# A change to a kernel

A Trainium2 kernel in raw Bass. Each change is traced through the code before it is run; then its result is given, and at the end why.

## The inputs

From the reference program:

~~~python
kernel_name = 'mk_vit_tower_d2_tok_img1024_r4_7f2948'
~~~

The reference program's inputs, by name, type and shape:

~~~text
x: float32 [8, 3, 256, 256]
L0_tok_scharr: float32 [2, 1, 3, 3]
L0_attn_w_qkv: float32 [256, 768]
L0_attn_b_qkv: float32 [768]
L0_attn_w_proj: float32 [256, 256]
L0_attn_b_proj: float32 [256]
L0_ffn_weight: float32 [256, 256]
L1_attn_W_qkv: float32 [768, 256]
L1_attn_b_qkv: float32 [768]
L1_attn_W_proj: float32 [256, 256]
L1_attn_b_proj: float32 [256]
L1_attn_proj_mat: float32 [64, 16]
L1_ffn_clip_x: float32 [1]
L1_ffn_clip_down: float32 [1]
L1_ffn_w_gate: float32 [704, 256]
L1_ffn_w_up: float32 [704, 256]
L1_ffn_w_down: float32 [256, 704]
~~~

## The kernel

This version passes the check below. Parts that the changes do not touch are left out, as marked.

~~~python
from contextlib import ExitStack
import concourse.bass as bass
from concourse import mybir
F32 = mybir.dt.float32
BF16 = mybir.dt.bfloat16
ALU = mybir.AluOpType
ACT = mybir.ActivationFunctionType
AX = mybir.AxisListType
RMAX = bass.bass_isa.ReduceOp.max
RADD = bass.bass_isa.ReduceOp.add
P = 128
IMG, CH, S, D = 8, 3, 256, 256
T = S // P
KC = D // P
NH, HD = 16, 16
NF = 64
VW = 32
SLOTS = NH * VW // P
HID = 704
MC = (HID + P - 1) // P
HLAST = HID - (MC - 1) * P
PARTS = 3
PRODUCTS = 6
STACK = PRODUCTS * HD
AUG = STACK + PARTS
GROUPS = 8
CT = 4
CHUNKS = IMG * T // CT
CTOK = CT * P
GRAY = (0.2989, 0.587, 0.114)
LN_EPS, TERN_EPS, FEAT_EPS, DEN_EPS = 1e-5, 1e-5, 1e-4, 1e-6
QMAX = 127.0
ROUND = 1.5 * 2.0 ** 23
N_STACK, N_COLS, N_MROW = (16 * 12, 16 * 6), 16 * 5, (16, 16 * 2)
STRIP = 32
STRIPS = S // STRIP
CONV_ROWS = 3 * STRIP + 6
ROWS_OF_PART = ((0, 3, 5), (1, 4), (2,))
KEY_ROWS_OF_PART = ((0, 1, 2), (3, 4), (5,))
PLACE = {"edges": 4, "turn0": 1, "q0": 1, "k0": 0, "v0": 1, "max0": 0, "heads0": 0,
         "proj0": 0, "turn1": 0, "ternary": 0, "turn2": 1, "q1": 0, "k1": 1, "v1": 0,
         "max1": 0, "kv": 1, "kv_turned": 1, "heads1": 1, "proj1": 1}
def later(b):
    return not (isinstance(b, int) and b == 0)
def present(i):
    return {k: not isinstance(i, int) or 0 <= i + k < IMG for k in range(-5, 6)}
def run_steps(engine, step, behind, ahead):
    for i in range(-ahead, behind + 1):
        step(i)
    with engine.Fori(behind + 1, IMG - ahead) as i:
        step(i)
    for i in range(IMG - ahead, IMG + behind):
        step(i)
def first(b):
    return isinstance(b, int) and b == 0
class Buffer:
    def __init__(self, tensor):
        self.tensor, self.note = tensor, None
# ... lines 59 to 64 left out
    def next_step(self):
        if self.note:
            s, p, k, ago = self.note
            self.note = (s, p, k, ago + 1)
def build(nc, x, scharr, w0, b0, wp0, bp0, wt, w1, b1, wp1, bp1, pm, clip_x, clip_d, wg, wu, wd, out):
    with ExitStack() as ctx:
        def sb(name, shape, dt=F32):
            return ctx.enter_context(nc.sbuf_tensor(name, shape, dt))
# ... lines 73 to 88 left out
def per_image_layers(nc, x, scharr, w0, b0, wp0, bp0, wt, w1, b1, wp1, bp1, pm, clip_x, clip_d, wg, wu, wd,
                     hall, xall, ident, identb, ones, small, stat, wT, wdT, scale, dcols, sig, xmaxs):
    with ExitStack() as ctx:
        def sb(name, shape, dt=F32):
            return ctx.enter_context(nc.sbuf_tensor(name, shape, dt))
        def psum(name, shape, dt=F32):
            return ctx.enter_context(nc.psum_tensor(name, shape, dt))
        def sem(name):
            return ctx.enter_context(nc.semaphore(name))
        def sems(name, n):
            return [sem(f"{name}{i}") for i in range(n)]
# ... lines 100 to 116 left out
        padded = nc.dram_tensor("padded_gray", (S + 2, D + 2), F32, kind="Internal").ap()
# ... lines 118 to 130 left out
        qs0 = sb("qs0", [AUG, NH, S], BF16)
# ... lines 132 to 170 left out
        def place(name):
            return places[PLACE[name]]
# ... lines 173 to 226 left out
        mrow_in = sems("mrow_in", 2)
        st_ps = sem("st_ps")
        exp_done = sem("exp_done")
        pv_done = sem("pv_done")
# ... lines 231 to 254 left out
        N_CONST, N_TAPS, N_QKV, N_SQUARE, N_MISC, N_PMS = 16, 16 * 7, 16 * 3, (16 * 3, 16 * 2), 16 * 3, 16 * 6
        BANDS = 6
        @block.sync
        def _(sp):
            def load(dst, src, s):
                sp.dma_start(dst, src).then_inc(s, 16)
            def load_column(dst, src, s):
                sp.dma_start(dst, src, allow_slow_non_contiguous=True).then_inc(s, 16)
            def load_x(b):
                if later(b):
                    sp.wait_ge(gray_done, b * 2)
                sp.dma_start(xin[:], x[b].rearrange("c (t p) w -> p (c t) w", p=P)).then_inc(x_in, 16)
            def write_padded(b):
                sp.wait_ge(gray_done, b * 2 + 2)
                sp.dma_start(padded[1:S + 1].rearrange("(t p) c -> p t c", p=P), gpad[:]).then_inc(padded_out, 16)
# ... lines 270 to 282 left out
            def stack0(qk, row, pi):
                dst = (qs0, ks0)[qk][row:STACK:PRODUCTS].rearrange("d (n c) s -> d n (c s)", c=2)
                sp.dma_start(dst, parts[0][:, pi, 2 * qk:2 * qk + 2, :].rearrange("p c s -> p (c s)")).then_inc(stack_in[0], 16)
            def stack1(row, pi):
                dst = qks1[row:STACK:PRODUCTS].rearrange("d n a c s -> d n (a c s)")
                sp.dma_start(dst, parts[1][:, pi].rearrange("p c s -> p (c s)")).then_inc(stack_in[1], 16)
# ... lines 289 to 308 left out
            def load_qkv(i, w, bq):
                load(wqkv[i][:], w.rearrange("(c p) n -> p c n", p=P), qkv_in[i])
                load_column(bqk[i][:], bq[0:2 * D].rearrange("(c p) -> p c", p=P), qkv_in[i])
                load(bv[i][:], bq[2 * D:3 * D].rearrange("(a n) -> a n", a=1).to_broadcast([P, D]), qkv_in[i])
            def load_square(i, wp, bp):
                load(wproj[i][:], wp.rearrange("(c p) n -> p c n", p=P), square_in[i])
                load(bproj[i][:], bp.rearrange("(a n) -> a n", a=1).to_broadcast([P, D]), square_in[i])
# ... lines 316 to 343 left out
            def step(i):
                here = present(i)
                if here[1]:
                    send_max(i + 1, 0)
                if here[0]:
                    for pi in range(PARTS):
                        stack_part(i, 1, pi)
                if here[3]:
                    write_padded(i + 3)
                    if first(i + 3):
                        read_columns(i + 3)
                        load_qkv(0, w0, b0)
                        load_x(i + 4)
                        rest_of_weights()
                    else:
                        read_columns(i + 3)
                if here[2]:
                    for pi in range(PARTS):
                        stack_part(i + 2, 0, pi)
                    if first(i + 2):
                        stack_projection()
                if here[3] and here[4] and not first(i + 3):
                    load_x(i + 4)
                if here[0]:
                    send_max(i, 1)
            run_steps(nc.sync, step, 0, 4)
        @block.gpsimd
        def _(pool):
# ... lines 372 to 406 left out
            def add_bias(b, L, tokens_done):
                pool.wait_ge(tokens_done, b + 1)
                if first(b):
                    pool.wait_ge(square_in[L], N_SQUARE[L])
                if later(b):
                    pool.wait_ge(h_add[L], b)
                g.tensor_tensor(hb[L][:], h[2 * L][:], bproj[L][:].unsqueeze(1).to_broadcast([P, T, D]),
                                ALU.add).then_inc(hb_done[L], 1)
            def ternary_mean():
                pool.wait_ge(tern_sum, 1)
                g.partition_all_reduce(stat[:, 5:6], stat[:, 4:5], P, RADD).then_inc(tern_mean, 1)
            def step(i):
                here = present(i)
                if here[0]:
                    add_bias(i, 0, h0_done)
                if here[-1]:
                    rstd_of(i - 1, 1)
                    rstd_of(i - 1, 2)
                if here[1]:
                    rstd_of(i + 1, 0)
                if here[-1]:
                    add_bias(i - 1, 1, h2_done)
                if here[-2]:
                    rstd_of(i - 2, 3)
                if here[1]:
                    if first(i + 1):
                        ternary_mean()
            run_steps(nc.gpsimd, step, 2, 1)
        @block.vector
        def _(dve):
# ... lines 437 to 455 left out
            def round_weights(k):
                w, q = ((wn[0], wq[0]), (wn[1], wq[1]), (wdn, wdq))[k]
                sc = (scale[0][:], scale[1][:], dscale[:])[k]
                n = KC if k == 2 else MC
                iv = winv[:, k * MC:k * MC + n]
                dve.wait_ge(w8_in[k], 16 if k == 2 else 32)
                if k == 0:
                    dve.wait_ge(w8_rows, 5)
                v.tensor_reduce(sc, w, AX.X, ALU.max, apply_absolute_value=True).then_inc(w8_scaled[k], 1)
                dve.wait_ge(w8_scaled[k], 1)
                v.tensor_scalar(sc, sc, 1.0 / QMAX, None, ALU.mult).then_inc(w8_scaled[k], 1)
                dve.wait_ge(w8_scaled[k], 2)
                v.reciprocal(iv, sc).then_inc(w8_scaled[k], 1)
                dve.wait_ge(w8_scaled[k], 3)
                for m in range(n):
                    v.tensor_scalar(w[:, m, :], w[:, m, :], iv[:, m:m + 1], ROUND, ALU.mult,
                                    ALU.add).then_inc(w8_scaled[k], 1)
                dve.wait_ge(w8_scaled[k], 3 + n)
                v.tensor_scalar(q, w, ROUND, None, ALU.subtract).then_inc(w8_round[k], 1)
                if k == 2:
                    for c in range(KC):
                        v.tensor_scalar(diag[:, c, :], ident[:], dscale[:, c:c + 1], None,
                                        ALU.mult).then_inc(w8_diag, 1)
            def gray(b):
                if first(b):
                    dve.wait_ge(pad_zeros, 1)
                if later(b):
                    dve.wait_ge(padded_out, b * 16)
                dve.wait_ge(gray_red_done, b + 1)
# ... lines 485 to 489 left out
            def tokens(b):
                if first(b):
                    dve.wait_ge(consts, N_CONST)
                dve.wait_ge(edge_abs, b + 1)
                if later(b):
                    dve.wait_ge(hb_done[0], b)
                v.tensor_tensor(h[0][:], edge[:, 0], edge[:, 1], ALU.add).then_inc(h0_done, 1)
            def tokens_of(b, k, t):
                return h[k][:, t, :] if k < 3 else hall[:, b, t * D:(t + 1) * D]
# ... lines 499 to 520 left out
            def values(b, L):
                if first(b):
                    dve.wait_ge(qkv_in[L], N_QKV)
                dve.wait_ge(qkv_ps[L], b * 3 + 3)
                src = place(f"v{L}").rearrange("p (t n e) -> p t n e", t=T, e=HD)
                bias = bv[L][:].rearrange("p (n e) -> p n e", e=HD).unsqueeze(1).to_broadcast([P, T, NH, HD])
                v.tensor_tensor(va[L][:, :, :, 0:HD], src, bias, ALU.add).then_inc(v_done[L], 1)
            def split_high(b, L):
                dve.wait_ge(high[L], b + 1)
                v.tensor_tensor(qkf[L][:], qkf[L][:], parts[L][:, 0], ALU.subtract).then_inc(rest[L], 1)
            def split_middle(b, L):
                dve.wait_ge(rest[L], b * 3 + 1)
                v.tensor_copy(parts[L][:, 1], qkf[L][:]).then_inc(rest[L], 1)
            def split_low(b, L):
                dve.wait_ge(rest[L], b * 3 + 2)
                v.tensor_tensor(parts[L][:, 2], qkf[L][:], parts[L][:, 1], ALU.subtract).then_inc(rest[L], 1)
            def split_max(b, L):
                n, per = msplit[L], (GROUPS, T)[L]
                dve.wait_ge(smax[L], b * per + per)
                v.tensor_copy(mpart[L][:, :, 0, :], negm[L][:]).then_inc(n, 1)
                dve.wait_ge(n, b * 4 + 1)
                v.tensor_tensor(mres[L][:], negm[L][:], mpart[L][:, :, 0, :], ALU.subtract).then_inc(n, 1)
                dve.wait_ge(n, b * 4 + 2)
                v.tensor_copy(mpart[L][:, :, 1, :], mres[L][:]).then_inc(n, 1)
                dve.wait_ge(n, b * 4 + 3)
                v.tensor_tensor(mpart[L][:, :, 2, :], mres[L][:], mpart[L][:, :, 1, :],
                                ALU.subtract).then_inc(n, 1)
            def score_max(b, groups):
                for g in groups:
                    t, n = g // 4, 4 * (g % 4)
                    dve.wait_ge(s_ps, b * GROUPS + (g + 1))
                    v.tensor_reduce(negm[0][:, t, n:n + 4],
                                    score[g % 2][:, :, :].rearrange("p a (b s) -> p (a b) s", b=2), AX.X,
                                    ALU.max, negate=True).then_inc(smax[0], 1)
            feats = [s[:, :, :].rearrange("p a (n f) -> p (a n) f", f=NF) for s in score]
            def query_max(b, t):
                dve.wait_ge(f_ps, b * 4 + (t + 1))
                v.tensor_reduce(negm[1][:, t, :], feats[t], AX.X, ALU.max, negate=True).then_inc(smax[1], 1)
# ... lines 559 to 565 left out
            def key_values(b):
                dve.wait_ge(kv_ps, b + 1)
                src = place("kv_turned")[:, 0:D].rearrange("p (q e) -> p q e", e=VW)
                for a in range(2):
                    rows = slice(NF * a, NF * a + NF)
                    v.tensor_copy(kvd[rows, :, a, :], src[rows]).then_inc(kv_done, 1)
            def normalise(b, L):
                dve.wait_ge(outb_ps[L], b + 1)
                if L == 0:
                    v.reciprocal(rec[L][:], o_view[:, :, :, HD]).then_inc(rec_done[L], 1)
                else:
                    v.tensor_scalar(den[:], o_view[:, :, :, HD], DEN_EPS, None, ALU.add).then_inc(den_done, 1)
                    dve.wait_ge(den_done, b + 1)
                    v.reciprocal(rec[L][:], den[:]).then_inc(rec_done[L], 1)
                dve.wait_ge(rec_done[L], b + 1)
                v.tensor_tensor(ao[:].rearrange("p t (n e) -> p t n e", e=HD), o_view[:, :, :, 0:HD],
                                rec[L][:].unsqueeze(3).to_broadcast([P, T, NH, HD]),
                                ALU.mult).then_inc(norm_done[L], 1)
            def residual(b, L):
                dve.wait_ge(hb_done[L], b + 1)
                dve.wait_ge(proj_ps[L], b + 1)
                dst = h[1][:] if L == 0 else hall[:, b, :].rearrange("p (t d) -> p t d", t=T)
                v.tensor_tensor(dst, place(f"proj{L}").rearrange("p (t d) -> p t d", t=T), hb[L][:], ALU.add).then_inc(h_add[L], 1)
            def ternary_residual(b):
                if later(b):
                    dve.wait_ge(hb_done[1], b)
                dve.wait_ge(ffn_ps, b + 1)
                v.tensor_tensor(h[2][:], place("ternary").rearrange("p (t d) -> p t d", t=T), h[1][:], ALU.add).then_inc(h2_done, 1)
            def scale_key_bias():
                dve.wait_ge(qkv_in[0], N_QKV)
                v.tensor_scalar(bqk[0][:, 2:4], bqk[0][:, 2:4], 0.25, None, ALU.mult).then_inc(bias_scaled, 1)
            def weights():
                dve.wait_ge(clip_exp, 1)
                v.tensor_scalar(clip[:], clip[:], 1.0, None, ALU.add).then_inc(clip_set, 1)
                dve.wait_ge(clip_set, 1)
                v.reciprocal(sig[:], clip[:]).then_inc(clip_set, 1)
                n = pm_split
                dve.wait_ge(misc_in, N_MISC)
                v.tensor_scalar(pmf[:], pmf[:], 0.5, None, ALU.mult).then_inc(n, 1)
                dve.wait_ge(n, 1)
                v.tensor_copy(pmp[:, 0, :], pmf[:]).then_inc(n, 1)
                dve.wait_ge(n, 2)
                v.tensor_tensor(pmr[:], pmf[:], pmp[:, 0, :], ALU.subtract).then_inc(n, 1)
                dve.wait_ge(n, 3)
                v.tensor_copy(pmp[:, 1, :], pmr[:]).then_inc(n, 1)
                dve.wait_ge(n, 4)
                v.tensor_tensor(pmp[:, 2, :], pmr[:], pmp[:, 1, :], ALU.subtract).then_inc(n, 1)
                dve.wait_ge(square_in[0], N_SQUARE[0])
                v.tensor_reduce(stat[:, 4:5], wtern[:], AX.XY, ALU.add,
                                apply_absolute_value=True).then_inc(tern_sum, 1)
                dve.wait_ge(tern_mean, 1)
                n = tern_set
                v.tensor_scalar(stat[:, 6:7], stat[:, 5:6], 1.0 / (D * D), TERN_EPS, ALU.mult, ALU.max).then_inc(n, 1)
                dve.wait_ge(n, 1)
                v.reciprocal(stat[:, 7:8], stat[:, 6:7]).then_inc(n, 1)
                dve.wait_ge(n, 2)
                v.tensor_scalar(wtern[:], wtern[:], stat[:, 7:8], ROUND, ALU.mult, ALU.add).then_inc(n, 1)
                dve.wait_ge(n, 3)
                v.tensor_scalar(wtern[:], wtern[:], ROUND, 1.0, ALU.subtract, ALU.min).then_inc(n, 1)
                dve.wait_ge(n, 4)
                v.tensor_scalar(wtern[:], wtern[:], -1.0, stat[:, 6:7], ALU.max, ALU.mult).then_inc(n, 1)
            def step(i):
                here = present(i)
                if here[-2]:
                    key_max(i - 2, 0)
                if here[-1]:
                    residual(i - 1, 0)
                if here[0]:
                    values(i, 0)
                if here[-1]:
                    norm_stats(i - 1, 1)
                if here[-2]:
                    key_max(i - 2, 1)
                if here[-1]:
                    norm_apply(i - 1, 1)
                if here[0]:
                    score_max(i, range(0, 4))
                if here[-1]:
                    ternary_residual(i - 1)
                if here[-2]:
                    key_values(i - 2)
                if here[-1]:
                    norm_stats(i - 1, 2)
                if here[0]:
                    score_max(i, (4,))
                if here[-1]:
                    norm_apply(i - 1, 2)
                if here[0]:
                    score_max(i, (5, 6, 7))
                    split_max(i, 0)
                if here[1]:
                    tokens(i + 1)
                    norm_stats(i + 1, 0)
                if here[-2]:
                    normalise(i - 2, 1)
                if here[-1]:
                    split_high(i - 1, 1)
                if here[1]:
                    norm_apply(i + 1, 0)
                    if first(i + 1):
                        empty_rows()
                        round_weights(0)
                if here[-1]:
                    split_middle(i - 1, 1)
                    split_low(i - 1, 1)
                if here[-2]:
                    residual(i - 2, 1)
                    norm_stats(i - 2, 3)
                    norm_apply(i - 2, 3)
                    largest(i - 2)
                if here[2]:
                    gray(i + 2)
                    if first(i + 2):
                        make_bands()
                        scale_key_bias()
                if here[-1]:
                    values(i - 1, 1)
                    query_max(i - 1, 0)
                    query_max(i - 1, 1)
                    split_max(i - 1, 1)
                if here[0]:
                    normalise(i, 0)
                if here[1]:
                    split_high(i + 1, 0)
                    split_middle(i + 1, 0)
                    split_low(i + 1, 0)
                    if first(i + 1):
                        round_weights(1)
                        round_weights(2)
                        weights()
            run_steps(nc.vector, step, 2, 2)
        @block.scalar
        def _(act):
            a = nc.scalar
            def gray_red(b):
                act.wait_ge(x_in, b * 16 + 16)
                if later(b):
                    act.wait_ge(gray_done, b * 2)
                a.activation(gray_r[:], xin[:, 0:2, :], ACT.Copy, scale=GRAY[0]).then_inc(gray_red_done, 1)
            def edge_maps(b):
                if later(b):
                    act.wait_ge(h0_done, b)
                act.wait_ge(conv_ps, b + 1)
                a.activation(edge.rearrange("p o t d -> p o (t d)"), place("edges")[:, :, :],
                             ACT.Abs, scale=0.5).then_inc(edge_abs, 1)
            def turned(b, k):
                if first(b) and k == 0:
                    act.wait_ge(consts, N_CONST)
                act.wait_ge(xt_ps[k], b + 1)
                a.activation(xt[:].rearrange("p c s -> p (c s)"), place(f"turn{k}"),
                             ACT.Copy).then_inc(xt_done[k], 1)
            def biased(b, L, qk):
                if first(b) and qk == 0:
                    act.wait_ge(qkv_in[L], N_QKV)
                    if L == 0:
                        act.wait_ge(bias_scaled, 1)
                act.wait_ge(qkv_ps[L], b * 3 + (qk + 1))
                for c in range(KC):
                    j = 2 * qk + c
                    a.activation(qkf[L][:, j, :], place(f"{'qk'[qk]}{L}")[:, c * S:(c + 1) * S], ACT.Identity,
                                 bias=bqk[L][:, j:j + 1],
                                 scale=0.25 if qk == 1 and L == 0 else 1.0).then_inc(qk_f32[L], 1)
            def high_parts(b, L):
                act.wait_ge(qk_f32[L], b * 4 + 4)
                a.activation(parts[L][:, 0], qkf[L][:], ACT.Copy).then_inc(high[L], 1)
            def max_rows(b, L):
                act.wait_ge(mt_ps[L], b + 1)
                a.activation(mt[L][:], max_ps[L][0:PARTS * NH, 0:S], ACT.Copy).then_inc(mt_done[L], 1)
            def softmax_exp(b, groups):
                for g in groups:
                    act.wait_ge(st_ps, b * GROUPS + (g + 1))
                    if g >= 4:
                        act.wait_ge(pv_done, b * 4 + (g // 2 - 1))
                    a.activation(pt[:, g % 4].rearrange("p h t s -> p h (t s)"), score[g % 2][:, :, :],
                                 ACT.Exp).then_inc(exp_done, 1)
            def key_exp(b, g):
                act.wait_ge(ksub, b * 2 + (g + 1))
                a.activation(kp[:, g, :], kp[:, g, :], ACT.Exp, bias=small[:, 4:5]).then_inc(kexp, 1)
            def query_exp(b, g):
                act.wait_ge(qf_ps, b * 2 + (g + 1))
                a.activation(qp[:, 4 * g:4 * g + 4, :].rearrange("p q s -> p (q s)"),
                             score[g][:, :, :].rearrange("p a s -> p (a s)"), ACT.Exp,
                             bias=small[:, 4:5]).then_inc(qexp, 1)
            def key_values(b):
                act.wait_ge(kvt_ps, b + 1)
                a.activation(kvt[:], place("kv")[:, 0:D], ACT.Copy).then_inc(kvt_done, 1)
            def heads_to_sbuf(b, L):
                act.wait_ge(pv_done if L == 0 else o1_ps, b * 4 + 4 if L == 0 else b + 1)
                a.activation(outt[:], heads_out[:, :, :].rearrange("p a s -> p (a s)"),
                             ACT.Copy).then_inc(outt_done[L], 1)
            def clip_exponents():
                act.wait_ge(misc_in, N_MISC)
                a.activation(clip[:], stat[:, 0:2], ACT.Exp, scale=-1.0).then_inc(clip_exp, 1)
            def turned_weights():
                for k in range(2):
                    act.wait_ge(w8_ps, k + 1)
                    a.activation(wT[k][:, :, 0:HID], score_b[k][:, :, 0:HID], ACT.Copy).then_inc(w8_done, 1)
                act.wait_ge(w8_ps, 3)
                a.activation(wdT[:, 0:4, :].rearrange("p m d -> p (m d)"), heads_b[:, 0, :],
                             ACT.Copy).then_inc(w8_done, 1)
                a.activation(wdT[:, 4, :], heads_b[:, 1, 0:D], ACT.Copy).then_inc(w8_done, 1)
                a.activation(wdT[0:HLAST, 5, :], heads_b[0:HLAST, 1, D:2 * D], ACT.Copy).then_inc(w8_done, 1)
                act.wait_ge(w8_ps, 4)
                a.activation(dcols[:], bank[0][:, 0:D], ACT.Copy).then_inc(w8_done, 1)
            def heads_turned(b, L):
                act.wait_ge(at_ps[L], b + 1)
                a.activation(at[:].rearrange("p c s -> p (c s)"), place(f"heads{L}"), ACT.Copy).then_inc(at_done[L], 1)
            def step(i):
                here = present(i)
                if here[-1]:
                    softmax_exp(i - 1, range(0, 6))
                if here[1]:
                    gray_red(i + 1)
                if here[0]:
                    turned(i, 0)
                if here[-1]:
                    softmax_exp(i - 1, (6, 7))
                if here[0]:
                    biased(i, 0, 0)
                if here[-1]:
                    heads_to_sbuf(i - 1, 0)
                if here[0]:
                    biased(i, 0, 1)
                    high_parts(i, 0)
                    if first(i):
                        clip_exponents()
                if here[-2]:
                    max_rows(i - 2, 1)
                if here[-1]:
                    heads_turned(i - 1, 0)
                if here[-2]:
                    key_exp(i - 2, 0)
                    key_exp(i - 2, 1)
                if here[1]:
                    edge_maps(i + 1)
                if here[0] and first(i):
                    turned_weights()
                if here[-1]:
                    turned(i - 1, 1)
                if here[-2]:
                    key_values(i - 2)
                    query_exp(i - 2, 0)
                    query_exp(i - 2, 1)
                if here[-1]:
                    turned(i - 1, 2)
                if here[-2]:
                    heads_to_sbuf(i - 2, 1)
                if here[-1]:
                    biased(i - 1, 1, 0)
                if here[0]:
                    max_rows(i, 0)
                if here[-1]:
                    biased(i - 1, 1, 1)
                    high_parts(i - 1, 1)
                if here[-2]:
                    heads_turned(i - 2, 1)
            run_steps(nc.scalar, step, 2, 1)
        @block.tensor
        def _(pe):
            mm = nc.tensor.matmul
            tr = nc.tensor.transpose
            scores = [Buffer(s) for s in score]
            heads = Buffer(heads_out)
            buffers = [Buffer(k) for k in bank] + scores + [heads]
            def fill(name, i, reader, per, count, lag):
                return buffers[PLACE[name]].fill(pe, i, reader, per, count, lag)
            def turn(src, dst):
                for c in range(KC):
                    for t in range(T):
                        last = tr(dst[:, c * S + t * P:c * S + (t + 1) * P], src[:, t, c * P:(c + 1) * P], ident[:])
                return last
            def conv(i, k, o):
                b, edges = i + k, place("edges")
                if o == 0:
                    fill("edges", i, edge_abs, 1, 1, -k)
                    pe.wait_ge(columns_in, b * N_COLS + N_COLS)
                    if first(b):
                        pe.wait_ge(taps_in, N_TAPS)
                        pe.wait_ge(bands, BANDS)
                for n in range(STRIPS):
                    q, t = n % 4, n // 4
                    last = mm(edges[STRIP * q:STRIP * (q + 1), o, t * D:(t + 1) * D], wconv[:, o, :], columns[0:CONV_ROWS, n, :],
                              start=True, stop=True)
                if o == 1:
                    last.then_inc(conv_ps, 1)
            def turn_tokens(i, k, site):
                dst = fill(f"turn{site}", i, xt_done[site], 1, 1, -k)
                if first(i + k) and site == 0:
                    pe.wait_ge(consts, N_CONST)
                pe.wait_ge(ln_done[site], (i + k) * 2 + 2)
                turn(xn[site], dst).then_inc(xt_ps[site], 1)
            def queries_keys(i, k, L, qk):
                dst = fill(f"{'qk'[qk]}{L}", i, qk_f32[L], 4, 2 * qk + 2, -k)
                if qk == 0:
                    if first(i + k):
                        pe.wait_ge(qkv_in[L], N_QKV)
                    pe.wait_ge(xt_done[2 * L], i + k + 1)
                for c in range(KC):
                    for kc in range(KC):
                        col = (2 * qk + c) * P
                        last = mm(dst[:, c * S:(c + 1) * S], wqkv[L][:, kc, col:col + P], xt[:, kc, :],
                                  start=(kc == 0), stop=(kc == KC - 1))
                last.then_inc(qkv_ps[L], 1)
            def square(dst, lhs, w):
                for t in range(T):
                    for kc in range(KC):
                        last = mm(dst[:, t * D:(t + 1) * D], lhs[:, kc, t * P:(t + 1) * P], w[:, kc, :],
                                  start=(kc == 0), stop=(kc == KC - 1))
                return last
            def value_product(i, k, L):
                dst = fill(f"v{L}", i, v_done[L], 1, 1, -k)
                square(dst, xt, wqkv[L][:, :, 2 * D:3 * D]).then_inc(qkv_ps[L], 1)
            def turn_max(i, k, L):
                b = i + k
                fill(f"max{L}", i, mt_done[L], 1, 1, -k)
                pe.wait_ge(msplit[L], b * 4 + 4)
                for t in range(T):
                    last = tr(max_ps[L][:, t * P:(t + 1) * P],
                              mpart[L][:, t, :, :].rearrange("p a n -> p (a n)"), identb[:])
                last.then_inc(mt_ps[L], 1)
            def row_scores(i, k, groups):
                b = i + k
                if groups[0] == 0:
                    pe.wait_ge(stack_in[0], b * N_STACK[0] + N_STACK[0])
                for g in groups:
                    t = g // 4
                    dst = scores[g % 2].fill(pe, i, smax[0], GROUPS, g + 1, -k)
                    for j in range(4):
                        n = 4 * (g % 4) + j
                        last = mm(dst[:, j // 2, (j % 2) * S:(j % 2 + 1) * S], qs0[0:STACK, n, t * P:(t + 1) * P],
                                  ks0[0:STACK, n, :], start=True, stop=True)
                    last.then_inc(s_ps, 1)
            def attend(i, k, r):
                b = i + k
                if r == 0:
                    pe.wait_ge(v_done[0], b + 1)
                    heads.fill(pe, i, outt_done[0], 1, 1, -k)
                pe.wait_ge(exp_done, b * GROUPS + (2 * r + 2))
                for kt in range(T):
                    for j in range(4):
                        g = 2 * r + j // 2
                        last = mm(o_slots[VW * j:VW * (j + 1), r, :], va[0][:, kt, 4 * r + j, :],
                                  pt[:, g % 4, j % 2, kt, :], start=(kt == 0), stop=(kt == T - 1))
                last.then_inc(pv_done, 1)
            def column_scores(i, k, groups):
                b = i + k
                if groups[0] == 0:
                    pe.wait_ge(mrow_in[0], b * 16 + 16)
                    if first(b):
                        pe.wait_ge(ones_rows, 2)
                for g in groups:
                    dst = scores[g % 2].fill(pe, i, exp_done, GROUPS, g + 1, -k)
                    for j in range(2):
                        n = 2 * g + j
                        for kt in range(T):
                            last = mm(dst[:, j, kt * S:(kt + 1) * S], ks0[0:AUG, n, kt * P:(kt + 1) * P],
                                      qs0[0:AUG, n, :], start=True, stop=True)
                    last.then_inc(st_ps, 1)
            def turn_heads(i, k, L):
                heads.fill(pe, i, norm_done[L], 1, 1, -k)
                pe.wait_ge(outt_done[L], i + k + 1)
                for t in range(T):
                    for q in range(SLOTS):
                        last = tr(heads_out[:, t, q * P:(q + 1) * P], outt[:, q * S + t * P:q * S + (t + 1) * P],
                                  ident[:])
                last.then_inc(outb_ps[L], 1)
            def features(i, k, qk, t):
                b = i + k
                if qk == 0 and t == 0:
                    pe.wait_ge(stack_in[1], b * N_STACK[1] + N_STACK[1])
                    if first(b):
                        pe.wait_ge(pms_in, N_PMS)
                reader = (smax[1], ksub)[qk]
                dst = scores[t].fill(pe, i, reader, 2, t + 1, -k)
                for n in range(NH):
                    last = mm(dst[:, n // 8, (n % 8) * NF:(n % 8 + 1) * NF], qks1[0:STACK, n // 2, qk, n % 2, t * P:(t + 1) * P],
                              pms[0:STACK, :], start=True, stop=True)
                last.then_inc(f_ps, 1)
            def query_features(i, k, g):
                b = i + k
                if g == 0:
                    pe.wait_ge(mrow_in[1], b * N_MROW[1] + N_MROW[1])
                dst = scores[g].fill(pe, i, qexp, 2, g + 1, -k)
                for q in range(4):
                    for j in range(2):
                        last = mm(dst[NF * j:NF * j + NF, q // 2, (q % 2) * S:(q % 2 + 1) * S], pms[:, :],
                                  qks1[:, 4 * g + q, 0, j, :], start=True, stop=True)
                last.then_inc(qf_ps, 1)
            def key_values(i, k):
                b = i + k
                dst = fill("kv", i, kvt_done, 1, 1, -k)
                pe.wait_ge(v_done[1], b + 1)
                pe.wait_ge(kexp, b * 2 + 2)
                for half in range(2):
                    for a in range(2):
                        col = P * half + NF * a
                        for t in range(T):
                            for j in range(4):
                                n = 2 * (4 * half + j) + a
                                last = mm(dst[VW * j:VW * (j + 1), col:col + NF], va[1][:, t, n, :],
                                          kp[:, t, n * NF:(n + 1) * NF], start=(t == 0), stop=(t == T - 1))
                last.then_inc(kvt_ps, 1)
            def turn_key_values(i, k):
                dst = fill("kv_turned", i, kv_done, 2, 2, -k)
                pe.wait_ge(kvt_done, i + k + 1)
                for half in range(2):
                    last = tr(dst[:, P * half:P * (half + 1)], kvt[:, P * half:P * (half + 1)], ident[:])
                last.then_inc(kv_ps, 1)
            def linear_heads(i, k):
                b = i + k
                heads.fill(pe, i, outt_done[1], 1, 1, -k)
                pe.wait_ge(qexp, b * 2 + 2)
                pe.wait_ge(kv_done, b * 2 + 2)
                for p in range(NH // 2):
                    rows = slice(2 * VW * (p % 2), 2 * VW * (p % 2 + 1))
                    last = mm(o_slots[rows, p // 2, :], kvd[:, p].rearrange("k a e -> k (a e)"), qp[:, p, :],
                              start=True, stop=True)
                last.then_inc(o1_ps, 1)
            def turn_normalised(i, k, L):
                dst = fill(f"heads{L}", i, at_done[L], 1, 1, -k)
                pe.wait_ge(norm_done[L], i + k + 1)
                turn(ao, dst).then_inc(at_ps[L], 1)
            def project(i, k, L):
                b = i + k
                dst = fill(f"proj{L}", i, h_add[L], 1, 1, -k)
                pe.wait_ge(at_done[L], b + 1)
                if isinstance(b, int) and b == 0:
                    pe.wait_ge(square_in[L], N_SQUARE[L])
                square(dst, at, wproj[L]).then_inc(proj_ps[L], 1)
            def ternary(i, k):
                b = i + k
                dst = fill("ternary", i, h2_done, 1, 1, -k)
                pe.wait_ge(xt_done[1], b + 1)
                if isinstance(b, int) and b == 0:
                    pe.wait_ge(tern_set, 5)
                square(dst, xt, wtern).then_inc(ffn_ps, 1)
            def turn_weights(i):
                for k in range(2):
                    scores[k].fill(pe, i, w8_done, 0, k + 1, 0)
                    pe.wait_ge(w8_round[k], 1)
                    for kc in range(KC):
                        for m, n in enumerate(w_rows):
                            last = tr(score_b[k][:, kc, m * P:m * P + n], wq[k][0:n, m, kc * P:(kc + 1) * P],
                                      identb[0:n, 0:n])
                    last.then_inc(w8_ps, 1)
                heads.fill(pe, i, w8_done, 0, 5, 0)
                pe.wait_ge(w8_round[2], 1)
                for m, n in enumerate(w_rows):
                    for kc in range(KC):
                        col = (m % 4) * D + kc * P
                        last = tr(heads_b[0:n, m // 4, col:col + P], wdq[:, kc, m * P:m * P + n], identb[:])
                last.then_inc(w8_ps, 1)
                buffers[0].fill(pe, i, w8_done, 0, 6, 0)
                pe.wait_ge(w8_diag, KC)
                for kc in range(KC):
                    last = mm(bank[0][:, kc * P:(kc + 1) * P], ones[:], diag[:, kc, :], start=True, stop=True)
                last.then_inc(w8_ps, 1)
            def step(i):
                here = present(i)
                if here[-1]:
                    column_scores(i, -1, (2, 3))
                    attend(i, -1, 0)
                    column_scores(i, -1, (4,))
                if here[0]:
                    turn_tokens(i, 0, 0)
                if here[-1]:
                    column_scores(i, -1, (5,))
                    attend(i, -1, 1)
                    column_scores(i, -1, (6, 7))
                    attend(i, -1, 2)
                if here[0]:
                    queries_keys(i, 0, 0, 0)
                if here[-2]:
                    features(i, -2, 0, 0)
                    features(i, -2, 0, 1)
                if here[-1]:
                    attend(i, -1, 3)
                if here[0]:
                    queries_keys(i, 0, 0, 1)
                if here[-1]:
                    turn_heads(i, -1, 0)
                if here[0]:
                    value_product(i, 0, 0)
                if here[-2]:
                    features(i, -2, 1, 0)
                    turn_max(i, -2, 1)
                if here[-1]:
                    turn_normalised(i, -1, 0)
                if here[-2]:
                    features(i, -2, 1, 1)
                if here[-1]:
                    project(i, -1, 0)
                if here[1]:
                    conv(i, 1, 0)
                if here[1]:
                    conv(i, 1, 1)
                if here[0] and first(i):
                    turn_weights(i)
                if here[0]:
                    row_scores(i, 0, (0, 1))
                if here[-1]:
                    turn_tokens(i, -1, 1)
                if here[-2]:
                    key_values(i, -2)
                if here[0]:
                    row_scores(i, 0, (2, 3))
                if here[-1]:
                    ternary(i, -1)
                if here[-2]:
                    query_features(i, -2, 0)
                    turn_key_values(i, -2)
                    query_features(i, -2, 1)
                if here[0]:
                    row_scores(i, 0, (4, 5))
                if here[-2]:
                    linear_heads(i, -2)
                if here[-1]:
                    turn_tokens(i, -1, 2)
                if here[0]:
                    row_scores(i, 0, (6, 7))
                if here[-1]:
                    queries_keys(i, -1, 1, 0)
                    queries_keys(i, -1, 1, 1)
                if here[0]:
                    turn_max(i, 0, 0)
                if here[-2]:
                    turn_heads(i, -2, 1)
                if here[-1]:
                    value_product(i, -1, 1)
                if here[-2]:
                    turn_normalised(i, -2, 1)
                if here[0]:
                    column_scores(i, 0, (0, 1))
                if here[-2]:
                    project(i, -2, 1)
                for buffer in buffers:
                    buffer.next_step()
            run_steps(nc.tensor, step, 2, 1)
def gated_feed_forward(nc, hres, xall, ident, identb, small, stat, wT, wdT, scale, dcols, sig, xmaxs, out):
    with ExitStack() as ctx:
        def sb(name, shape, dt=F32):
            return ctx.enter_context(nc.sbuf_tensor(name, shape, dt))
        def psum(name, shape, dt=F32):
            return ctx.enter_context(nc.psum_tensor(name, shape, dt))
        def sem(name):
            return ctx.enter_context(nc.semaphore(name))
        HALF = MC // 2 * CTOK
        GU = 3
        POOL_UNITS = (1,4)
        DVE_UNITS = tuple(m for m in range(MC) if m not in POOL_UNITS)
        NPU, NDU = len(POOL_UNITS), len(DVE_UNITS)
        ROUND_AT = 1
        BETWEEN = {2: 1, 3: 2, 4: 3}
        scale_x = [sb(f"ffn_scale_x{i}", [P, MC]) for i in range(2)]
        dcols_h = sb("ffn_dcols_h", [P, D])
        yx = sb("yx", [P, CT * D])
        zx = sb("zx", [P, CT * D], BF16)
        xq = sb("xq", [P, CHUNKS, CT * D], BF16)
        xqT = sb("xqT", [P, CHUNKS, KC * CTOK], BF16)
        act_gate = sb("act_gate", [P, GU, CTOK])
        pool_gate = sb("pool_gate", [P, NPU, CTOK])
        pool_up = sb("pool_up", [P, NPU, CTOK])
        hid = sb("hid", [P, CHUNKS, MC * CTOK])
        hmax = sb("hmax", [P, CHUNKS, 2])
        yh = sb("yh", [P, 2, HALF])
        zh = sb("zh", [P, 2, HALF], BF16)
        hq = [sb(f"hq{i}", [P, 2, HALF], BF16) for i in range(2)]
        tmp = sb("ffn_tmp", [P, 2, 2, D])
        fence = sb("ffn_fence", [P, 1])
        gu = [psum(f"gu{i}", [P, 2, 512]) for i in range(GU)]
        down = [psum(f"down{i}", [P, 512]) for i in range(2)]
        turned_ps = [k[:, :].bitcast(BF16) for k in down]
        xmax = sem("ffn_xmax")
        gmax = sem("ffn_gmax")
        all_max_ps = sem("ffn_all_max_ps")
        stat_set = sem("ffn_stat_set")
        x_scales = sem("ffn_x_scales")
        x_round = sem("ffn_x_round")
        xq_done = sem("ffn_xq_done")
        xqt_ps = sem("ffn_xqt_ps")
        silu_table = sem("ffn_silu_table")
        xqt_done = sem("ffn_xqt_done")
        gu_ps = sem("ffn_gu_ps")
        silu = sem("ffn_silu")
        pool_silu = sem("ffn_pool_silu")
        up_copied = sem("ffn_up_copied")
        hid_done = sem("ffn_hid_done")
        pool_hid = sem("ffn_pool_hid")
        hmax_done = sem("ffn_hmax_done")
        h_scaled = sem("ffn_h_scaled")
        h_round = sem("ffn_h_round")
        hq_done = sem("ffn_hq_done")
        dcols_set = sem("ffn_dcols_set")
        down_ps = sem("ffn_down_ps")
        scaled = sem("ffn_scaled")
        out_done = sem("ffn_out_done")
        stored = sem("ffn_stored")
        block = ctx.enter_context(nc.Block())
# ... lines 1164 to 1167 left out
        def _(sp):
            def store(b):
                sp.wait_ge(out_done, b + 1)
                sp.dma_start(out[b].rearrange("(t p) d -> p t d", p=P),
                             hres[:, b, :].rearrange("p (t d) -> p t d", t=T)).then_inc(stored, 16)
            with nc.sync.Fori(0, IMG) as b:
                store(b)
            sp.wait_ge(stored, 16 * IMG)
        @block.gpsimd
        def _(pool):
            g = nc.gpsimd
            def hidden(c):
                for j, m in enumerate(POOL_UNITS):
                    pool.wait_ge(up_copied, c * NPU + (j + 1))
                    g.tensor_tensor(hid[:, c, m * CTOK:(m + 1) * CTOK], pool_gate[:, j, :], pool_up[:, j, :],
                                    ALU.mult).then_inc(pool_hid, 1)
            hidden(0)
            with nc.gpsimd.Fori(1, CHUNKS) as c:
                hidden(c)
            for b in range(IMG):
                pool.wait_ge(scaled, b + 1)
                g.tensor_tensor(hres[:, b, :], tmp[:, b % 2].rearrange("p t d -> p (t d)"), hres[:, b, :],
                                ALU.add).then_inc(out_done, 1)
        @block.scalar
        def _(act):
            a = nc.scalar
            def copy_turned(c):
                act.wait_ge(xqt_ps, c + 1)
                a.activation(xqT[:, c, :], turned_ps[c % 2], ACT.Copy).then_inc(xqt_done, 1)
            def hidden(c, between=None):
                for m in range(MC):
                    if between and m in between:
                        copy_turned(between[m])
                    act.wait_ge(gu_ps, c * MC + (m + 1))
                    if m in POOL_UNITS:
                        j = POOL_UNITS.index(m)
                        if later(c):
                            act.wait_ge(pool_hid, c * NPU + (j + 1 - NPU))
                        a.activation(pool_gate[:, j, :], gu[m % GU][:, 0, :], ACT.Silu,
                                     scale=scale_x[0][:, m:m + 1]).then_inc(pool_silu, 1)
                        a.activation(pool_up[:, j, :], gu[m % GU][:, 1, :], ACT.Copy,
                                     scale=scale_x[1][:, m:m + 1]).then_inc(up_copied, 1)
                    else:
                        a.activation(act_gate[:, m % GU, :], gu[m % GU][:, 0, :], ACT.Silu,
                                     scale=scale_x[0][:, m:m + 1]).then_inc(silu, 1)
            def rounded(c):
                for k in range(2):
                    act.wait_ge(h_scaled, c * 2 + (k + 1))
                    if c > 0:
                        act.wait_ge(hq_done, c * 2 + (k - 1))
                    a.activation(zh[:, k, :], yh[:, k, :], ACT.Identity, bias=small[:, 6:7]).then_inc(h_round, 1)
            a.activation(act_gate[:, 0, 0:1], small[:, 0:1], ACT.Silu).then_inc(silu_table, 1)
            copy_turned(0)
            act.wait_ge(silu_table, 1)
            act.wait_ge(x_scales, 2)
            hidden(0, BETWEEN)
            with nc.scalar.Fori(1, CHUNKS) as c:
                hidden(c)
            for c in range(CHUNKS):
                rounded(c)
        @block.vector
        def _(dve):
# ... lines 1230 to 1261 left out
            def hidden(c, between=None):
                for j, m in enumerate(DVE_UNITS):
                    if m == 2 and later(c):
                        half_max(c - 1, 1)
                    if m == 5:
                        half_max(c, 0)
                    if between and j == ROUND_AT:
                        round_input(3)
                    dve.wait_ge(silu, c * NDU + (j + 1))
# ... lines 1271 to 1311 left out
        def _(pe):
            mm = nc.tensor.matmul
            tr = nc.tensor.transpose
            def turn_input(c):
                if c >= 2:
                    pe.wait_ge(xqt_done, c - 1)
                pe.wait_ge(xq_done, c + 1)
                for kc in range(KC):
                    for t in range(CT):
                        last = tr(turned_ps[c % 2][:, kc * CTOK + t * P:kc * CTOK + (t + 1) * P],
                                  xq[:, c, t * D + kc * P:t * D + (kc + 1) * P], identb[:])
                last.then_inc(xqt_ps, 1)
            def up_read(c, m):
                if m % MC in POOL_UNITS:
                    pe.wait_ge(up_copied, c * NPU + (POOL_UNITS.index(m % MC) + 1 + m // MC * NPU))
                else:
                    pe.wait_ge(hid_done, c * NDU + (DVE_UNITS.index(m % MC) + 1 + m // MC * NDU))
            def hidden(c, first=False):
                for m in range(MC):
                    if not (first and m < GU):
                        up_read(c, m - GU)
                    if first and m in BETWEEN:
                        turn_input(BETWEEN[m])
                    if m == 0:
                        pe.wait_ge(xqt_done, c + 1)
                    for i in range(2):
                        for kc in range(KC):
                            last = mm(gu[m % GU][:, i, :], wT[i][:, kc, m * P:(m + 1) * P],
                                      xqT[:, c, kc * CTOK:(kc + 1) * CTOK], start=(kc == 0), stop=(kc == KC - 1))
                    last.then_inc(gu_ps, 1)
            def output(c):
                pe.wait_ge(hq_done, c * 2 + 2)
                for j in range(2):
                    if c >= 2:
                        pe.wait_ge(scaled, c * 2 + (j - 3))
                    for t in range(2):
                        for m in range(MC):
                            last = mm(down_of[c % 2][j][:, t * D:(t + 1) * D],
                                      hq_m[c % 2][:, m, (2 * j + t) * P:(2 * j + t + 1) * P], wdT[:, m, :],
                                      start=(m == 0), stop=(m == MC - 1))
                    last.then_inc(down_ps, 1)
            def over_partitions(k):
                pe.wait_ge(xmax, k + 1)
                mm(down[1][:, 0:P], stat[:, 8 + k:9 + k].to_broadcast([P, P]), ident[:], start=True,
                   stop=True).then_inc(all_max_ps, 1)
            over_partitions(0)
            turn_input(0)
            hidden(0, True)
            with nc.tensor.Fori(1, CHUNKS) as c:
                hidden(c)
            over_partitions(1)
            for c in range(CHUNKS):
                output(c)
_INS = ["x", "L0_tok_scharr", "L0_attn_w_qkv", "L0_attn_b_qkv", "L0_attn_w_proj", "L0_attn_b_proj",
# ... lines 1366 to 1368 left out
_TURNED = {"L0_ffn_weight", "L1_attn_W_qkv", "L1_attn_W_proj", "L1_attn_proj_mat"}
_HEADS = {"L0_attn_w_qkv", "L0_attn_b_qkv", "L1_attn_W_qkv", "L1_attn_b_qkv"}
def _reorder_heads(a):
    import numpy as np
    cols = np.arange(2 * D).reshape(2, NH // 2, 2, HD).transpose(0, 2, 3, 1).reshape(-1)
    return a[..., np.concatenate([cols, np.arange(2 * D, 3 * D)])]
def kernel(**inputs):
# ... lines 1376 to 1380 left out
    for name in _INS:
# ... lines 1382 to 1386 left out
        args.append(nc.dram_tensor(f"in_{name}", a.shape, mybir.dt.from_np(a.dtype), kind="ExternalInput").ap())
    args.append(nc.dram_tensor("out_h", (IMG, S, D), F32, kind="ExternalOutput").ap())
# ... lines 1389 to 1391 left out
~~~

## The check

Each version is built for the chip and then run in the instruction-level simulator with its race detector on. The run must end, and the outputs must be finite and agree with the reference within bounds. A version can fail by a data race, a semaphore race, a deadlock, NaN or inf, wrong values, a read of memory that it has not written, or a refusal by the build. The simulator fills memory that was never written with NaN and refuses most reads of bytes that still belong to an earlier tile.

## Change 1, to the kernel above

~~~diff
--- before.py
+++ after.py
@@ -680,11 +680,6 @@
                         scale_key_bias()
                 if here[-1]:
                     values(i - 1, 1)
-                    query_max(i - 1, 0)
-                    query_max(i - 1, 1)
-                    split_max(i - 1, 1)
-                if here[0]:
-                    normalise(i, 0)
                 if here[1]:
                     split_high(i + 1, 0)
                     split_middle(i + 1, 0)
@@ -693,6 +688,12 @@
                         round_weights(1)
                         round_weights(2)
                         weights()
+                if here[-1]:
+                    query_max(i - 1, 0)
+                    query_max(i - 1, 1)
+                    split_max(i - 1, 1)
+                if here[0]:
+                    normalise(i, 0)
             run_steps(nc.vector, step, 2, 2)
         @block.scalar
         def _(act):
@@ -727,6 +728,8 @@
                                  scale=0.25 if qk == 1 and L == 0 else 1.0).then_inc(qk_f32[L], 1)
             def high_parts(b, L):
                 act.wait_ge(qk_f32[L], b * 4 + 4)
+                if L == 0 and later(b):
+                    act.wait_ge(st_ps, b * GROUPS)
                 a.activation(parts[L][:, 0], qkf[L][:], ACT.Copy).then_inc(high[L], 1)
             def max_rows(b, L):
                 act.wait_ge(mt_ps[L], b + 1)
@@ -773,22 +776,26 @@
             def step(i):
                 here = present(i)
                 if here[-1]:
-                    softmax_exp(i - 1, range(0, 6))
+                    softmax_exp(i - 1, range(0, 4))
+                if here[0]:
+                    turned(i, 0)
                 if here[1]:
                     gray_red(i + 1)
-                if here[0]:
-                    turned(i, 0)
-                if here[-1]:
-                    softmax_exp(i - 1, (6, 7))
+                if here[-1]:
+                    softmax_exp(i - 1, (4,))
                 if here[0]:
                     biased(i, 0, 0)
                 if here[-1]:
-                    heads_to_sbuf(i - 1, 0)
+                    softmax_exp(i - 1, (5,))
                 if here[0]:
                     biased(i, 0, 1)
                     high_parts(i, 0)
                     if first(i):
                         clip_exponents()
+                if here[-1]:
+                    softmax_exp(i - 1, (6, 7))
+                if here[-1]:
+                    heads_to_sbuf(i - 1, 0)
                 if here[-2]:
                     max_rows(i - 2, 1)
                 if here[-1]:
@@ -1024,28 +1031,30 @@
                 here = present(i)
                 if here[-1]:
                     column_scores(i, -1, (2, 3))
+                if here[0]:
+                    turn_tokens(i, 0, 0)
+                if here[-1]:
                     attend(i, -1, 0)
                     column_scores(i, -1, (4,))
                 if here[0]:
-                    turn_tokens(i, 0, 0)
+                    queries_keys(i, 0, 0, 0)
                 if here[-1]:
                     column_scores(i, -1, (5,))
                     attend(i, -1, 1)
+                if here[0]:
+                    queries_keys(i, 0, 0, 1)
+                if here[-1]:
                     column_scores(i, -1, (6, 7))
                     attend(i, -1, 2)
                 if here[0]:
-                    queries_keys(i, 0, 0, 0)
+                    value_product(i, 0, 0)
+                if here[-1]:
+                    attend(i, -1, 3)
                 if here[-2]:
                     features(i, -2, 0, 0)
                     features(i, -2, 0, 1)
                 if here[-1]:
-                    attend(i, -1, 3)
-                if here[0]:
-                    queries_keys(i, 0, 0, 1)
-                if here[-1]:
                     turn_heads(i, -1, 0)
-                if here[0]:
-                    value_product(i, 0, 0)
                 if here[-2]:
                     features(i, -2, 1, 0)
                     turn_max(i, -2, 1)
~~~

### Trace

1. The hunks in order.
 - DVE `step`: `query_max`/`split_max` of image i-1 and `normalise(i, 0)` move behind `split_high/middle/low(i + 1, 0)`. Touched, among others: `negm[1]`, `mpart[1]`, `ao`, `qkf[0]`, `parts[0]`.
 - ACT `high_parts`: adds `act.wait_ge(st_ps, b * GROUPS)` for L == 0, later b.
 - ACT `step`: exps are cut into 0-3, 4, 5, (6, 7); `turned(i, 0)`, `gray_red` and `biased` go between; `high_parts(i, 0)` now precedes exps 6, 7.
 - PE `step`: `turn_tokens`, both `queries_keys` and `value_product` of image i move among the column scores and attends of i-1; `features(i, -2, 0, *)` move behind attend 3. Banks 0, 1, both scores and heads are touched.

2. Added wait. For b=1 it needs `st_ps` 8, for b=4 it needs 32, for b=7 it needs 56. Each column group increments once, so image b-1 ends at exactly b*8. At b=0, `later` is false. Can PE reach groups 6 and 7 first? Group 6 fills score[0] after exp 4, group 7 fills score[1] after exp 5; both precede `high_parts` on ACT. Exp 4 waits `pv_done` (i-1)*4+1, from attend 0, which PE issues before group 4. That cycle does not exist.

3. PE items ahead of groups 6, 7. `turn_tokens(i,0)` fills bank 1 after proj1 of i-3, read by `residual(i-3,1)` in DVE step i-1, before `gray`. `queries_keys(i,0,0,0)` needs `xt_done[0]` i+1, and `turned(i,0)` sits before exp 4. `queries_keys(i,0,0,1)` fills bank 0 after v1 of i-2, read by `values(i-2,1)`, still before the moved splits in DVE step i-1. Attend 1 needs exps 0-3. All are available.

4. DVE now stalls on `high[0]` of image i before `query_max(i-2)` and `normalise(i-1,0)`. Does anything leading to that high need these two? PE asks for `smax[1]` in `features(i-2,1,0)`, and produces `outb_ps[0]` in `turn_heads`; both lie after groups 6, 7 and attend 3. `features(i-2,0,t)` fill after exps 6, 7, which follow `high_parts` on ACT without needing DVE. No circle closes.

5. `gray_red(i+1)` now follows `turned(i,0)`. DVE `gray(i+1)` in step i-1 waits for it, but `norm_apply(i,0)`, placed before `gray`, supplies `ln_done[0]`. The body of `norm_apply` is left out; its call position is printed. In the first trips, ACT step -1 runs only `gray_red(0)` and `edge_maps(0)`; at step 8, here[0] is false and only the exps and heads remain.

6. `value_product(i,0)` now precedes attend 3 of i-1, while `values(i,0)` overwrites `va[0]`, which that attend reads. `values` waits only `qkv_ps[0]` i*3+3. Is the overwrite early? In DVE step i, `residual(i-1,0)` stands before it and waits `proj_ps[0]` i. `project(i-1,0)` follows attend 3 on PE, and the Trainium skill's TensorE page says matmuls complete in program order. For i=0 there is no earlier attend. The read is ordered before the write.

7. Could v0 waiting in bank 1 stall PE? `max1`, `heads0` and `proj0` use bank 0; the next bank 1 user is `kv`, after `project(i-1,0)`, so `values(i,0)` can run. The v0 fill itself waits for the q0 half of `qk_f32`.

8. `qs0`/`ks0` of i-1 are read by groups 6, 7 while image i is restacked. Earlier, exp 7 stood before `high_parts`. Now `high[0]` itself follows all eight `st_ps`; `split_high` waits on high, and middle and low wait through `rest`. `stack_part` is left out, but its source part is produced behind this chain. `qkf[0]` reuse: exp 4 of i-1 depends on that image's `mrow_in`, hence on later DVE work than `split_low(i-1,0)`.

9. Other reuse. `xt` is overwritten after `xt_ps[0]`, behind all of PE step i-1. `pt` slots 0, 1 wait for attend 0, slots 2, 3 for attend 1. `outt` waits `pv_done` i*4. The fill order in each bank, score and heads stays turn0/q0/v0, k0/max1, columns/features, attend/turn_heads. `features` still precede `query_features` for `qks1`.

10. SP step i-2 sends `write_padded(i+1)`, then stack (i,0), then `send_max(i-2,1)`; the new DVE order, gray, split, split_max, agrees. Operands and shapes do not change. The riskiest access is the `va[0]` overwrite, closed by `residual`'s `proj_ps` wait; restacking is closed by the added `st_ps` wait. A pass is forecast, with the hidden stack and fill bodies as residual risk.

Verdict before the run: it passes the check (chance of passing: 88 in 100).

### Result

The version passed the check. It also gave the right result on a Trainium2 chip.

## Why change 1 passed

A near version failed with a data race:

~~~text
RaceCondition: Single-core race (core 0)
WRITE(qs0) without proper synchronization with prior op READ(qs0) which is PE instruction #174, but this WRITE is only synchronized with PE instructions through #172. The current op is SDMA packets on HWDGE queue of SP (qSPDynamicHW) engines 0,1,2,3,4,5,6,7,8,9,10,11,12,13,14,15 (#67 on engine 0).
Prior Instruction I-2213 :  PE Matmult out=[dt.float32@score0_set+256:[[1024, 128], [1, 256]]] in=[dt.bfloat16@qs0_set+3072:[[4096, 99], [1, 256]], dt.bfloat16@ks0_set+3200:[[4096, 99], [1, 128]]] start_tensor_calc=True stop_tensor_calc=True tile_size=(128, 128) tile_position=(0, 0) 
[cut]
~~~

From that version to this one:

~~~diff
--- before.py
+++ after.py
@@ -729,4 +729,6 @@
             def high_parts(b, L):
                 act.wait_ge(qk_f32[L], b * 4 + 4)
+                if L == 0 and later(b):
+                    act.wait_ge(st_ps, b * GROUPS)
                 a.activation(parts[L][:, 0], qkf[L][:], ACT.Copy).then_inc(high[L], 1)
             def max_rows(b, L):
~~~

It could most easily have broken at the restacking of `qs0`. In ACT `step`, `high_parts(i, 0)` now precedes `softmax_exp(i - 1, (6, 7))`; before, exp 7's `act.wait_ge(st_ps, b * GROUPS + (g + 1))` stood ahead of it and covered all eight column groups. The only difference from the near version is `act.wait_ge(st_ps, b * GROUPS)` under `if L == 0 and later(b):`.

The message shows what that line prevents. `qs0_set+3072` is n = 12, because each head takes 256 elements. `ks0_set+3200` is 12*256 + 128, so kt = 1. With n = 2g + j this is group 6, j = 0, and the output `score0_set+256` agrees. The write is an SP queue DMA, likely `stack0` for the next image.

Without the wait, the latest PE work behind `high_parts` is the k0 half, which PE issues just before `column_scores(i, -1, (6, 7))`. That likely is #172, and #174 is then group 6's second matmul.

The deciding rule comes from the message and the code: a DMA's write must be ordered after a PE read of the same bytes by a wait. `split_high` waits for `high[0]`, and the later parts wait through `rest`, so the added wait covers all three. `stack_part` is left out. The near version on a chip was not run.

The trace in hindsight. The forecast was right. Step 8 decided it: it found that exp 7 had guarded `high_parts`, and that `high[0]` now follows all eight `st_ps`.

Step 5 is false in "only the exps and heads remain": at ACT step 8, here[-1] and here[-2] still hold, so `turned(7, 1)`, `turned(7, 2)`, `biased(7, 1, 0)`, `high_parts(7, 1)`, `key_exp(6, 0)` and `max_rows(6, 1)`, among others, run too. The verdict does not depend on it.

The other numbers recount: 8, 32 and 56 in step 2, `proj_ps` i in step 6, `pv_done` i*4 in step 9. Steps 2, 3, 7, 8 and 9 lean partly on the unprinted `fill`, `stack_part` or `send_max`. The pass settles the doubts about deadlock and restacking for this version.

To carry over. When a producer is moved ahead of work whose wait also protected a buffer's last readers, find the count that wait covered, and check that another wait reaches the same count before the buffer is rewritten.
